# A change to a kernel

A Trainium2 kernel in raw Bass. Each change is traced through the code before it is run; then its result is given, and at the end why.

## The inputs

From the reference program:

~~~python
kernel_name = 'mk_gnn_preln_d2_gnn_r8_9c9a03'
~~~

The reference program's inputs, by name, type and shape:

~~~text
x: float32 [6250, 128]
src: int32 [206250]
dst: int32 [206250]
edge_attr_64: float32 [206250, 64]
L0_gnn_W: float32 [128, 128]
L0_gnn_att_src: float32 [1, 4, 32]
L0_gnn_att_dst: float32 [1, 4, 32]
L0_gnn_bias: float32 [128]
L1_gnn_W1: float32 [320, 256]
L1_gnn_b1: float32 [256]
L1_gnn_W2: float32 [256, 128]
L1_gnn_b2: float32 [128]
~~~

## The kernel

This version passes the check below. Parts that the changes do not touch are left out, as marked.

~~~python
import concourse.bass as bass
from concourse import mybir
from contextlib import ExitStack
F32 = mybir.dt.float32
BF16 = mybir.dt.bfloat16
I32 = mybir.dt.int32
ALU = mybir.AluOpType
ACT = mybir.ActivationFunctionType
AX = mybir.AxisListType
ENG = mybir.EngineType
P = 128
N = 6250
D = 128
E = 206250
DE = 64
HID = 256
H = 4
DH = D // H
NT = -(-N // P)
NLAST = N - (NT - 1) * P
NPAD = NT * P
T = -(-E // P)
ELAST = E - (T - 1) * P
BT = 26
NB = T // BT
TG = 124
NG = T // TG
TP = T + BT
RB = 28
GW = D + H
XC = D + 2 * H
MW = DH + 2
BIG = 1e30
EPS = 1e-5
SLOPE = 0.2
NC = 7
NCH = NT // NC
# ... lines 38 to 43 left out
NTURN = NPAIR // SB
XROWS = NPAIR * GR
FILLR = 4 * P
NFILL = -(-(XROWS - E) // FILLR)
# ... lines 48 to 50 left out
RK = CK // NT
# ... lines 52 to 54 left out
def gnn(nc, x, src, dst, ea, W, asrc, adst, bias, W1, b1, W2, b2, out):
    h_tab = nc.dram_tensor("h_tab", (NPAD, GW), F32).ap()
# ... lines 57 to 63 left out
    with ctx:
        WORDS = 53120
        arena = ctx.enter_context(nc.sbuf_tensor("arena", [P, WORDS], F32))
        PSB = [ctx.enter_context(nc.psum_tensor(f"bank{i}", [P, CK], F32)) for i in range(8)]
        def sem(name):
            if name not in sems:
                sems[name] = ctx.enter_context(nc.semaphore(name))
            return sems[name]
        class Region:
            def __init__(self, start, end=WORDS):
                self.at, self.end = start, end
            def __call__(self, shape, dt=F32, parts=P):
# ... lines 76 to 87 left out
                self.at += words
                assert self.at <= self.end, (self.at, self.end)
# ... lines 90 to 96 stand in the diff
        run0, rend, eps = K([NT]), K([NT], I32, 1), K([1])
        mean, rstd = K([NT]), K([NT])
        w1n, w1e, w2_sb = K([2, HID]), K([HID]), K([2, D])
        biasB, b2B, b1r = K([D]), K([D]), K([HID], F32, 1)
        tri, band = K([P], BF16), K([2 * BT + 1], BF16)
        tri27, col27, row26 = K([BT], F32, BT + 1), K([BT + 1], F32, BT + 1), K([1], F32, BT + 1)
# ... lines 103 to 114 stand in the diff
        Z0 = Y.at
        S = Region(X0, Y0)
# ... lines 117 to 121 left out
        S = Region(X0 + 3 * NG * P * 2)
# ... lines 123 to 125 left out
        S = Region(Z0)
        isrc, dE, nE = S([TP], I32), S([TP]), S([TP])
# ... lines 128 to 135 stand in the diff
        CF, CB, cin = S([H, BT + 1], F32, 1), S([H, BT], F32, 1), S([2, H, BT], F32, 1)
        y12, ym, R = S([2, H, BT]), S([H, BT]), S([H, BT])
        ZZ, LL, DF, WT = S([3, H, BT]), S([3, H, BT]), S([2, H, BT]), S([2, H, BT])
        ru, fac = S([5, H], F32, 1), S([H])
        Qt = Region(X0, Y0)([NT + 1, 3, HID], BF16)
        S = Region(Y1)
        hs, xi, t1, x1c, sqm, h2, h2T = (S([NC, D]) for _ in range(7))
        den, rec, m7, v7 = S([NC, H]), S([NC, H]), S([NC]), S([NC])
# ... lines 144 to 150 stand in the diff
        accB, XR, OHp = S([NT, XW]), S([NS, CP, PR * XW]), S([SB, PR, P])
        ohTp, hp, hid = S([2, PR, P], BF16), S([2, PR, HID]), S([2, PR, XW])
# ... lines 153 to 171 stand in the diff
                bin_row[0:1, bass.ds(b * RB, count)], engines=[engine], min_val=0, max_val=NT - 1,
                skip_runtime_bounds_check_because="a node's tile, clamped at 0")[1]
# ... lines 174 to 178 left out
        def _(sp):
# ... lines 180 to 187 left out
                sp.dma_start(xr[r0:r0 + FILLR, :].rearrange("(p j) w -> p j w", p=P), zfill).then_inc(sem("filled"), 16)
# ... lines 189 to 191 left out
            with sp.Fori(0, NT) as b:
# ... lines 193 to 195 left out
                sp.wait_ge(sem("filled"), 16 * NFILL + 16 * b)
                sp.dma_start(xr[bass.ds(r, GR), :].rearrange("(p j) w -> p j w", p=P), zfill[:, 0:2, :]).then_inc(sem("filled"), 16)
            sp.wait_ge(sem("pb_out"), 16)
# ... lines 199 to 205 stand in the diff
                    sp.wait_ge(sem("x1_ready"), c)
                sp.dma_start(hs, rows(h_tab)[:, :, 0:D]).then_inc(sem("hs_in"), 16)
# ... lines 208 to 211 left out
                sp.dma_start(p_tab[:, c * NC * 3 * HID:(c + 1) * NC * 3 * HID], flat(Pst)).then_inc(sem("p_out"), 16)
# ... lines 213 to 252 left out
            sp.wait_ge(sem("stored"), 16 * (NCH + 1))
        @block.gpsimd
        def _(pool):
            M = nc.gpsimd
            M.memset(rI[:, :, (NG - 1) * P:], -1).then_inc(sem("ipad"), 1)
            M.memset(xs[:, NT - 1, :], 0.0).then_inc(sem("xpad"), 1)
            M.memset(ident, 0.0).then_inc(sem("c0"), 1)
            pool.wait_ge(sem("c0"), 1)
            M.affine_select(out=ident, in_=ident, compare_op=ALU.not_equal, fill=1.0, base=0,
# ... lines 262 to 273 stand in the diff
            M.memset(zfill[:, :, HID:XW], -1.0).then_inc(sem("zf_ready"), 1)
            M.memset(aT[:, NT, :], 0.0).then_inc(sem("aT0"), 1)
            M.memset(acc, 0.0).then_inc(sem("acc_done"), 1)
            for m in (tri, tri27):
                M.memset(m, 1.0).then_inc(sem("c1"), 1)
            for m in (band, col27, row26):
                M.memset(m, 0.0).then_inc(sem("c1"), 1)
            pool.wait_ge(sem("c1"), 5)
            M.affine_select(out=tri, in_=tri, compare_op=ALU.is_gt, fill=0.0, base=0, pattern=[[1, P]], channel_multiplier=-1).then_inc(sem("c1"), 1)
            M.affine_select(out=tri27, in_=tri27, compare_op=ALU.is_gt, fill=0.0, base=0, pattern=[[1, BT]], channel_multiplier=-1).then_inc(sem("c1"), 1)
            M.affine_select(out=row26, in_=row26, compare_op=ALU.not_equal, fill=1.0, base=-BT, pattern=[[0, 1]], channel_multiplier=1).then_inc(sem("c1"), 1)
            M.memset(band[:, BT:BT + 1], 1.0).then_inc(sem("c1"), 1)
            M.memset(col27[:, BT:BT + 1], 1.0).then_inc(sem("c1"), 1)
            M.iota(dump, pattern=[[0, 1]], base=XROWS, channel_multiplier=1, allow_small_or_imprecise_dtypes=True).then_inc(sem("c1"), 1)
            pool.wait_ge(sem("c1"), 11)
            M.affine_select(out=tri27, in_=tri27, compare_op=ALU.not_equal, fill=1.0, base=-BT, pattern=[[0, BT]], channel_multiplier=1).then_inc(sem("c1"), 1)
            pool.wait_ge(sem("hx_used"), NCH)
            M.iota(k256, pattern=[[GR, PBJ]], base=0, channel_multiplier=GR * PBJ,
                   allow_small_or_imprecise_dtypes=True).then_inc(sem("k256_ready"), 1)
# ... lines 293 to 305 stand in the diff
                for q in range(2):
                    gather(i, q)
            pool.wait_ge(sem("filled"), 16 * (NFILL + NT))
# ... lines 309 to 318 left out
        def _(act):
            A = nc.scalar
# ... lines 321 to 331 left out
            act.dma_start(w1n[:, 0, :], W1[0:D, :]).then_inc(sem("w1_in"), 16)
            act.dma_start(w1n[:, 1, :], W1[D:2 * D, :]).then_inc(sem("w1_in"), 16)
            act.dma_start(w1e[0:DE, :], W1[2 * D:, :]).then_inc(sem("w1_in"), 16)
            act.dma_start(w1e[DE:P, :], W1[2 * D:, :]).then_inc(sem("w1_in"), 16)
            act.dma_start(w2_sb, W2.rearrange("(k p) f -> p k f", p=P)).then_inc(sem("w1_in"), 16)
            act.dma_start(biasB, bias.partition_broadcast(P)).then_inc(sem("w1_in"), 16)
            act.dma_start(b2B, b2.partition_broadcast(P)).then_inc(sem("w1_in"), 16)
            act.dma_start(b1r, b1.rearrange("(a n) -> a n", a=1)).then_inc(sem("w1_in"), 16)
            act.wait_ge(sem("xc_ready"), 1)
# ... lines 341 to 347 stand in the diff
                A.activation(flat(hcT[:, 0:4, :]), PSB[0][:], ACT.Copy)
                A.activation(flat(hcT[:, 4:NC, :]), PSB[1][:, 0:(NC - 4) * P], ACT.Copy).then_inc(sem("hcT_ready"), 1)
                act.wait_ge(sem("hx_ready"), c + 1)
                A.activation(aT[:, bass.ds(c * NC, NC), :], hx[:, :, D:], ACT.Copy).then_inc(sem("hx_used"), 1)
                act.dma_start(h_tab[bass.ds(c * (NC * P), NC * P), :].rearrange("(n p) f -> p n f", p=P),
# ... lines 353 to 380 stand in the diff
                act.wait_ge(sem("v_sum"), c + 1)
                A.activation(m7, v7, ACT.Sqrt, bias=eps, scale=1.0 / D).then_inc(sem("s_ready"), 1)
                act.wait_ge(sem("h2T_ps"), c + 1)
                A.activation(flat(h2T[:, 0:4, :]), PSB[0][:], ACT.Copy)
                A.activation(flat(h2T[:, 4:NC, :]), PSB[1][:, 0:(NC - 4) * P], ACT.Copy).then_inc(sem("h2T_ready"), 1)
# ... lines 386 to 454 left out
        def _(dve):
            V = nc.vector
            k = [0]
            def link(ins):
                k[0] += 1
                ins.then_inc(sem("dve_prep"), 1)
                dve.wait_ge(sem("dve_prep"), k[0])
# ... lines 462 to 473 left out
            V.tensor_tensor(xs, xs, rstd.unsqueeze(2).to_broadcast([P, NT, D]), ALU.subtract).then_inc(sem("xc_ready"), 1)
# ... lines 475 to 478 left out
                V.tensor_copy(dE[:, g * TG:(g + 1) * TG], v[:, 1, :])
                V.tensor_copy(nE[:, g * TG:(g + 1) * TG], v[:, 2, :]).then_inc(sem("eT_used"), 1)
# ... lines 481 to 487 stand in the diff
            V.tensor_copy(wx, PSB[4][:, 0:XC]).then_inc(sem("wx_ready"), 1)
            dve.wait_ge(sem("std_ready"), 1)
# ... lines 490 to 498 left out
                    dve.wait_ge(sem("hx_used"), c)
# ... lines 500 to 512 left out
                dve.wait_ge(sem("rows_ps"), 2 * j + 2)
# ... lines 514 to 565 left out
            link(V.tensor_tensor(pbc, cnt[:, 6, :].unsqueeze(1).to_broadcast([P, PBJ, NT]),
                                 k256.unsqueeze(2).to_broadcast([P, PBJ, NT]), ALU.is_le))
            link(V.tensor_reduce(pbf, pbc, AX.X, ALU.add))
# ... lines 569 to 670 stand in the diff
                a = acc[:, c * NC:(c + 1) * NC, :].rearrange("p n (h m) -> p n h m", h=H)
                hv = lambda v: v.rearrange("p n (h o) -> p n h o", h=H)
                wide = lambda v: v.unsqueeze(3).to_broadcast([P, NC, H, DH])
                link(V.tensor_tensor(den, a[:, :, :, DH], a[:, :, :, DH + 1], ALU.add))
# ... lines 675 to 705 left out
            def targets(i, q, first=False):
                b, n = 2 * i + q, 2 * i + q + 1
                B = b * BT
                hi = hiE[:, bass.ds(B, BT)]
                V.tensor_tensor(oh49[:, q, :, :], hi.unsqueeze(2).to_broadcast([P, BT, NT]),
                                iota49.unsqueeze(1).to_broadcast([P, BT, NT]), ALU.is_equal).then_inc(sem("b49_ready"), 1)
# ... lines 712 to 716 left out
                V.scalar_tensor_tensor(Rb[:, q, :, HID], hi, -float(P), srcE[:, bass.ds(B, BT)], ALU.mult, ALU.add)
                def hotb(t):
# ... lines 719 to 725 stand in the diff
                    if not (first and q == 0 and j < 2):
                        dve.wait_ge(sem("main_done"), 2 * Gp - 2)
                    V.tensor_copy(EAT[:, (j + q) % 2, :], PSB[4][:, 0:P]).then_inc(sem("ea_out"), 1)
                def rank(m):
                    lo, hi_ = m * RK, min((m + 1) * RK, BT)
                    dve.wait_ge(sem("rk_ps"), 3 * b + m + 1)
                    V.tensor_tensor(t49[:, lo:hi_, :], PSB[5 + m % 2][:, 0:(hi_ - lo) * NT].rearrange("p (t b) -> p t b", b=NT),
                                    oh49[:, q, lo:hi_, :], ALU.mult).then_inc(sem("rk_used"), 1)
# ... lines 734 to 777 left out
            def add_up(g, m, reg):
                dve.wait_ge(sem("seg_ps"), g + 1)
                dve.wait_ge(sem("accB_done"), g + 1)
                a = flat(accB[:, bass.ds(reg, 1), :])
                V.tensor_tensor(a, a, PSB[4 + m % 2][:, 0:XW], ALU.add).then_inc(sem("accB_done"), 1)
            def sources(i, first=False):
                regs = pair_bins(ENG.DVE, i)
# ... lines 785 to 793 left out
            regs = pair_bins(ENG.DVE, NTURN)
# ... lines 795 to 799 left out
            for c in range(NCH):
# ... lines 801 to 809 left out
                V.tensor_tensor(flat(fo2[:, 0:4, :]), flat(fo[:, 0:4, :]), PSB[4][:], ALU.add)
# ... lines 811 to 817 stand in the diff
                    pe.wait_ge(sem("eT_used"), g - 1)
# ... lines 819 to 824 left out
            pe.matmul(PSB[4][:, D:XC], w_sb, attb, start=True, stop=True).then_inc(sem("wx_ps"), 1)
# ... lines 826 to 845 left out
                pe.matmul(PSB[2][0:1, 0:hi - lo], last127, dE[:, lo:hi], start=True, stop=True).then_inc(sem("rows_ps"), 1)
                pe.matmul(PSB[3][0:1, 0:hi - lo], last127, tmpr[:, lo:hi], start=True, stop=True).then_inc(sem("rows_ps"), 1)
# ... lines 848 to 855 left out
            def count(b, s, start=False, stop=False):
                pe.wait_ge(sem("oh49_ready"), b + 1)
                for m in range(3):
                    lo, hi = m * RK, min((m + 1) * RK, BT)
# ... lines 860 to 863 left out
            with pe.Fori(1, NB // 2 - 1) as i:
                for q in range(2):
# ... lines 866 to 919 stand in the diff
                    last = pe.transpose(PSB[j // 4][:, (j % 4) * P:(j % 4 + 1) * P], h2[:, j, :], ident)
                last.then_inc(sem("h2T_ps"), 1)
                pe.wait_ge(sem("h2T_ready"), c + 1)
                for j in range(NC):
# ... lines 924 to 927 left out
                    pe.matmul(PSB[2 + n % 6][:, 0:HID], ones[0:1, :], b1r, start=False, stop=True).then_inc(sem("pq_ps"), 1)
            def targets(i, q, first=False, final=False):
                b, n = 2 * i + q, 2 * i + q + 1
                B = b * BT
                regs = bins(ENG.PE, b, BT)
                def turn(t):
# ... lines 934 to 940 stand in the diff
                        pe.wait_ge(sem("ea_out"), b * (BT // 2) + j)
                    pe.transpose(PSB[4][:, 0:P], flat(EAb[:, q, 2 * j:2 * j + 2, :]), ident).then_inc(sem("eaT_ps"), 1)
# ... lines 943 to 955 left out
                def rank(m):
                    lo, hi = m * RK, min((m + 1) * RK, BT)
# ... lines 958 to 1020 left out
            def sources(i, first=False):
                regs = pair_bins(ENG.PE, i)
# ... lines 1023 to 1033 left out
            regs = pair_bins(ENG.PE, NTURN)
# ... lines 1035 to 1069 left out
~~~

## The check

Each version is built for the chip and then run in the instruction-level simulator with its race detector on. The run must end, and the outputs must be finite and agree with the reference within bounds. A version can fail by a data race, a semaphore race, a deadlock, NaN or inf, wrong values, a read of memory that it has not written, or a refusal by the build. The simulator fills memory that was never written with NaN and refuses most reads of bytes that still belong to an earlier tile.

## Change 1, to the kernel above

~~~diff
--- before.py
+++ after.py
@@ -90,7 +90,7 @@
                 return v
         K = Region(0)
         ident, ones, iota = K([P]), K([P]), K([2 * P])
-        identb, onesb, iota49 = K([P], BF16), K([P], BF16), K([NT], BF16)
+        identb, onesb, iota49, iotab = K([P], BF16), K([P], BF16), K([NT], BF16), K([2 * P], BF16)
         srcE, dBE = K([TP]), K([TP])
         hiE, lastE = K([TP], BF16), K([TP], BF16)
         bin_row = K([(NB + 1) * RB], I32, 1)
@@ -103,12 +103,13 @@
         dump = K([1])
         X0 = K.at
         X = Region(X0)
-        G, OH = X([2, BT, GW]), X([2, BT, 2 * P])
+        G, OHb = X([2, BT, GW]), X([2, BT, 2 * P], BF16)
+        X([6500])
         Y0 = X.at
         Y = Region(Y0)
         acc = Y([NT + 1, H * MW])
         Y1 = Y.at
-        aT = Y([NT + 1, 2 * H])
+        aT, aT3 = Y([NT + 1, 2 * H]), Y([NT + 1, 3, 2 * H], BF16)
         s1E, s2E = Y([TP], BF16), Y([TP], BF16)
         thruF, thruB, contN = Y([TP], BF16, 1), Y([TP], BF16, 1), Y([TP], F32, 1)
         zfill = Y([FILLR // P, XW])
@@ -128,8 +129,8 @@
         lastr, lflag, tmpr = S([TP], F32, 1), S([TP], F32, 1), S([TP])
         irow = isrc
         S = Region(Z0)
-        ohT, msg, idx = S([2, 2 * P]), S([BT, H, MW]), S([2, BT], I32)
-        abS, vE, isl4 = S([BT, 2 * H]), S([H, BT]), S([H, BT])
+        aRes, ohT, OH, msg, idx = S([NT + 1, 2 * H]), S([2, 2 * P], BF16), S([4, 2 * P]), S([BT, H, MW]), S([2, BT], I32)
+        abS, vE, isl4 = S([2, BT, 2 * H]), S([H, BT]), S([H, BT])
         rb, FT, BK = S([P + 1], F32, H * BT), S([P], F32, H * BT), S([P], F32, H * BT)
         resF, resB = S([H, BT + 1], F32, 1), S([H, BT], F32, 1)
         rowF, rowB = S([H, BT + 1], F32, 1), S([H, BT], F32, 1)
@@ -144,7 +145,7 @@
         Pst, res = S([NC, 3, HID], BF16), S([2, 2, HID])
         S = Region(Y0)
         Rb, EAb, EAT = S([2, BT, XW]), S([2, BT, DE]), S([2, P])
-        OHb, ohTb, oh49 = S([4, 2 * P], BF16), S([2, 2 * P], BF16), S([2, BT, NT], BF16)
+        OHr, ohTb, oh49 = S([4, 2 * P], BF16), S([2, 2 * P], BF16), S([2, BT, NT], BF16)
         cnt27, t49, posf, padf, pos = S([2, NT], F32, BT + 1), S([BT, NT]), S([BT]), S([BT]), S([2, BT], I32)
         Pt = Region(X0, Y0)([NT, 3, HID], BF16)
         S = Region(Y0)
@@ -153,19 +154,18 @@
         pbrow = S([NPAIR + 16], I32, 1)
         S = Region(X0, Y0)
         stg, sT, x1b, fo, fo2 = S([NC, HID]), S([NC, HID]), S([NC, D]), S([NC, D]), S([NC, D])
-        ab_ps = PSB[2][:, 0:BT * 2 * H].rearrange("p (t c) -> p t c", c=2 * H)
+        ab_ps = [PSB[j][:, 0:BT // 2 * 3 * 2 * H].rearrange("p (t s c) -> p t s c", s=3, c=2 * H) for j in (2, 7)]
         vT_ps = PSB[5][0:H * BT, 0:P]
         rT_ps = PSB[5][0:H * BT, P:2 * P]
         BE_ps = PSB[6][:, 0:H * BT].rearrange("p (h t) -> p h t", h=H)
         fac_ps = PSB[6][:, 128:128 + H]
-        rows_ps = PSB[7][0:1, 0:2 * H * BT]
-        bc_ps = PSB[7][:, 256:256 + 2 * H * BT].rearrange("p (c h t) -> p c h t", c=2, h=H)
+        rows_ps = PSB[5][0:1, 256:256 + 2 * H * BT]
+        bc_ps = PSB[6][:, 256:256 + 2 * H * BT].rearrange("p (c h t) -> p c h t", c=2, h=H)
         def flat(v):
             d = dims(len(v.shape) - 1)
             return v.rearrange(f"p {d} -> p ({d})") if len(v.shape) > 2 else v
         chunks = [(c, min(c + CK, TP)) for c in range(0, TP, CK)]
         e0 = (NG - 1) * TG * P
-        NCONST = 14
         block = ctx.enter_context(nc.Block())
         def bins(engine, b, count):
             return nc.values_load_multi_w_load_instructions(
@@ -199,7 +199,7 @@
             sp.wait_ge(sem("x_out"), 16)
             sp.wait_ge(sem("filled"), 16 * (NFILL + NT))
             sp.wait_ge(sem("acc_done"), 1 + NB * (BT + 1))
-            sp.wait_ge(sem("expanded"), (NB + 1) * BT)
+            sp.wait_ge(sem("expanded"), NB * BT)
             for c in range(NCH):
                 rows = lambda v: v[c * NC * P:(c + 1) * NC * P, :].rearrange("(n p) f -> p n f", p=P)
                 if c:
@@ -262,12 +262,14 @@
                             pattern=[[-1, P]], channel_multiplier=1).then_inc(sem("c0"), 1)
             M.iota(iota, pattern=[[1, 2 * P]], base=0, channel_multiplier=0,
                    allow_small_or_imprecise_dtypes=True).then_inc(sem("c0"), 1)
+            M.iota(iotab, pattern=[[1, 2 * P]], base=0, channel_multiplier=0,
+                   allow_small_or_imprecise_dtypes=True).then_inc(sem("c0"), 1)
             M.iota(iota49, pattern=[[1, NT]], base=0, channel_multiplier=0,
                    allow_small_or_imprecise_dtypes=True).then_inc(sem("c0"), 1)
             M.memset(ones, 1.0).then_inc(sem("c0"), 1)
             M.memset(onesb, 1.0).then_inc(sem("c0"), 1)
             M.memset(eps, EPS).then_inc(sem("c0"), 1)
-            pool.wait_ge(sem("c0"), 7)
+            pool.wait_ge(sem("c0"), 8)
             M.tensor_copy(identb, ident).then_inc(sem("c0"), 1)
             M.memset(zfill, 0.0).then_inc(sem("zf_ready"), 1)
             pool.wait_ge(sem("zf_ready"), 1)
@@ -293,13 +295,14 @@
             pool.wait_ge(sem("h_out"), 16 * NCH)
             def gather(i, q, first=False):
                 pool.wait_ge(sem("idx_ready"), 2 * i + q + 1)
-                if not first:
-                    pool.wait_ge(sem("msg_ready"), 2 * (2 * i + q - 1))
-                pool.nop(nofuse=True)
-                for t in range(BT):
-                    pool.indirect_dma_start(G[:, q, t, :], None, h_tab,
-                                            bass.IndirectOffsetOnAxis(ap=idx[:, q, t:t + 1], axis=0)
-                                            ).then_inc(sem(f"gath{q}"), 16)
+                for h in range(2):
+                    if not first:
+                        pool.wait_ge(sem("msg_ready"), 2 * (2 * i + q - 2) + h + 1)
+                    pool.nop(nofuse=True)
+                    for t in range(h * (BT // 2), (h + 1) * (BT // 2)):
+                        pool.indirect_dma_start(G[:, q, t, :], None, h_tab,
+                                                bass.IndirectOffsetOnAxis(ap=idx[:, q, t:t + 1], axis=0)
+                                                ).then_inc(sem(f"gath{q}"), 16)
             gather(0, 0, True)
             gather(0, 1, True)
             with pool.Fori(1, NB // 2) as i:
@@ -341,7 +344,7 @@
             act.wait_ge(sem("eT_used"), NG)
             A.activation(sq, xs, ACT.Square).then_inc(sem("sq_ready"), 1)
             act.wait_ge(sem("var_ready"), 1)
-            act.wait_ge(sem("c0"), 8)
+            act.wait_ge(sem("c0"), 9)
             A.activation(rstd, mean, ACT.Sqrt, bias=eps, scale=1.0 / D).then_inc(sem("std_ready"), 1)
             def chunk(c, first=False):
                 act.wait_ge(sem("hT_ps"), c + 1)
@@ -353,28 +356,58 @@
                               hx[:, :, 0:GW]).then_inc(sem("h_out"), 16)
             with act.Fori(0, NCH) as c:
                 chunk(c)
-            def turn_out(b, t):
+            def turn_out(b, t, first=False):
                 act.wait_ge(sem("ohT_ps"), b * BT + t + 1)
-                if t >= 2:
+                if not (first and t < 2):
                     act.wait_ge(sem("expanded"), b * BT + t - 1)
-                A.activation(ohT[:, t % 2, :], PSB[t % 2][:, 0:2 * P], ACT.Copy).then_inc(sem("ohT_ready"), 1)
+                A.activation(ohT[:, t % 2, :], PSB[t % 2][:].bitcast(BF16)[:, 0:2 * P], ACT.Copy).then_inc(sem("ohT_ready"), 1)
+            def widen(b, q, t, first=False):
+                if not (first and t < 4):
+                    act.wait_ge(sem("agg_ready"), b * BT + t - 3)
+                act.wait_ge(sem("oh_ready"), b * BT + t + 1)
+                A.activation(OH[:, (t + 2 * q) % 4, :], OHb[:, q, t, :], ACT.Copy).then_inc(sem("wide_ready"), 1)
+            def chain_isl(b):
+                A.activation(isl4, lastE[:, bass.ds(b * BT, BT)].unsqueeze(1).to_broadcast([P, H, BT]),
+                             ACT.Copy, scale=-BIG).then_inc(sem("isl_ready"), 1)
+            def chain_rb(b):
+                act.wait_ge(sem("rT_ready"), b + 1)
+                A.activation(rb[:, 1:P + 1], rT_ps, ACT.Copy).then_inc(sem("rb_ready"), 1)
+            def chain_exp(b, first=False):
+                act.wait_ge(sem("df_ready"), b + 1)
+                if not first:
+                    act.wait_ge(sem("msg_ready"), 2 * b)
+                A.activation(WT, DF, ACT.Exp).then_inc(sem("wt_ready"), 1)
+                act.wait_ge(sem("ru_ready"), b + 1)
+                A.activation(ru[:, 4, :], ru[:, 3, :], ACT.Exp).then_inc(sem("f_ready"), 1)
+            act.wait_ge(sem("rb_init"), 1)
             for t in range(BT):
-                turn_out(0, t)
-            with act.Fori(0, NB // 2) as i:
+                turn_out(0, t, True)
+            chain_isl(0)
+            chain_rb(0)
+            for t in range(BT):
+                turn_out(1, t)
+            chain_exp(0, True)
+            def batch(b, q, ahead2=True, ahead1=True, first=False):
+                widen(b, q, 0, first)
+                for t in range(BT):
+                    if t < BT - 1:
+                        widen(b, q, t + 1, first)
+                    if ahead2:
+                        turn_out(b + 2, t)
+                    if ahead1 and t == 1:
+                        act.wait_ge(sem("vT_ready"), b + 1)
+                        chain_isl(b + 1)
+                    if ahead1 and t == 3:
+                        chain_rb(b + 1)
+                    if ahead1 and t == 22:
+                        chain_exp(b + 1)
+            batch(0, 0, first=True)
+            batch(1, 1)
+            with act.Fori(1, NB // 2 - 1) as i:
                 for q in range(2):
-                    b = 2 * i + q
-                    A.activation(isl4, lastE[:, bass.ds(b * BT, BT)].unsqueeze(1).to_broadcast([P, H, BT]),
-                                 ACT.Copy, scale=-BIG).then_inc(sem("isl_ready"), 1)
-                    act.wait_ge(sem("expanded"), b * BT + BT)
-                    A.activation(abS, ab_ps, ACT.Copy).then_inc(sem("ab_ready"), 1)
-                    act.wait_ge(sem("rT_ready"), b + 1)
-                    A.activation(rb[:, 1:P + 1], rT_ps, ACT.Copy).then_inc(sem("rb_ready"), 1)
-                    act.wait_ge(sem("df_ready"), b + 1)
-                    A.activation(WT, DF, ACT.Exp).then_inc(sem("wt_ready"), 1)
-                    act.wait_ge(sem("ru_ready"), b + 1)
-                    A.activation(ru[:, 4, :], ru[:, 3, :], ACT.Exp).then_inc(sem("f_ready"), 1)
-                    for t in range(BT):
-                        turn_out(b + 1, t)
+                    batch(2 * i + q, q)
+            batch(NB - 2, 0, ahead2=False)
+            batch(NB - 1, 1, ahead2=False, ahead1=False)
             for c in range(NCH):
                 act.wait_ge(sem("t_cent"), c + 1)
                 A.activation(sqm, t1, ACT.Square).then_inc(sem("sqm_ready"), 1)
@@ -481,7 +514,7 @@
             dve.wait_ge(sem("sq_ready"), 1)
             V.tensor_reduce(mean, sq, AX.X, ALU.add).then_inc(sem("var_ready"), 1)
             dve.wait_ge(sem("w_in"), 48)
-            dve.wait_ge(sem("c0"), 8)
+            dve.wait_ge(sem("c0"), 9)
             V.tensor_scalar(attb[:, 0:H], hm, att[:, 0:1], None, ALU.mult)
             V.tensor_scalar(attb[:, H:], hm, att[:, 1:2], None, ALU.mult).then_inc(sem("attb_ready"), 1)
             dve.wait_ge(sem("wx_ps"), 1)
@@ -569,102 +602,157 @@
             link(V.tensor_scalar(pbf, pbf, float(NT - 1), None, ALU.min))
             V.tensor_copy(pbi, pbf).then_inc(sem("pbi_ready"), 1)
             dve.wait_ge(sem("pb_out"), 16)
-            V.memset(rb, -BIG)
+            V.memset(rb, -BIG).then_inc(sem("rb_init"), 1)
             V.memset(resF, -BIG)
             V.memset(resB, -BIG)
             V.memset(CF, -BIG)
             link(V.memset(cin, -BIG))
+            dve.wait_ge(sem("hx_used"), NCH)
+            dve.wait_ge(sem("aT0"), 1)
+            link(V.tensor_copy(aT3[:, :, 0, :], aT))
+            link(V.tensor_tensor(aRes, aT, aT3[:, :, 0, :], ALU.subtract))
+            link(V.tensor_copy(aT3[:, :, 1, :], aRes))
+            V.tensor_tensor(aT3[:, :, 2, :], aRes, aT3[:, :, 1, :], ALU.subtract).then_inc(sem("aT3_ready"), 1)
             def indices(b, s):
                 V.tensor_scalar(idx[:, s, :], srcE[:, bass.ds(b * BT, BT)], 0.0, None, ALU.max).then_inc(sem("idx_ready"), 1)
-            def hot(b, s, t):
-                V.tensor_scalar(OH[:, s, t, :], iota, dBE[:, bass.ds(b * BT + t, 1)], None, ALU.is_equal).then_inc(sem("oh_ready"), 1)
-            indices(0, 0)
-            for t in range(BT):
-                hot(0, 0, t)
-            def weights(i, q):
-                b, n = 2 * i + q, 2 * i + q + 1
-                B = b * BT
+            def hot(b, s, t, first=False):
+                if not first:
+                    dve.wait_ge(sem("wide_ready"), (b - 2) * BT + t + 1)
+                V.tensor_scalar(OHb[:, s, t, :], iotab, dBE[:, bass.ds(b * BT + t, 1)], None, ALU.is_equal).then_inc(sem("oh_ready"), 1)
+            def logits(b, q, half):
+                dve.wait_ge(sem("expanded"), b * BT + (half + 1) * (BT // 2))
+                V.tensor_reduce(abS[:, q, half * (BT // 2):(half + 1) * (BT // 2), :], ab_ps[half].rearrange("p t s c -> p t c s"),
+                                AX.X, ALU.add).then_inc(sem("ab_out"), 1)
+            def chain(b, q, step, i):
+                n, B = b + 1, b * BT
                 row = lambda v: v[:, bass.ds(B, BT)].unsqueeze(1).to_broadcast([1, H, BT])
-                V.tensor_copy(resF[:, :, 1:], row(thruF))
-                V.tensor_copy(resB[:, :, 0:BT - 1], thruB[:, bass.ds(B, BT - 1)].unsqueeze(1).to_broadcast([1, H, BT - 1]))
-                V.tensor_copy(rowF[:, :, 0:1], CF[:, :, BT:]).then_inc(sem("rres_ready"), 1)
-                dve.wait_ge(sem(f"gath{q}"), 16 * BT * (i + 1))
-                dve.wait_ge(sem("ab_ready"), n)
-                g4 = G[:, q, :, D:GW].rearrange("p t h -> p h t")
-                as4 = abS[:, :, 0:H].rearrange("p t h -> p h t")
-                ad4 = abS[:, :, H:].rearrange("p t h -> p h t")
-                V.tensor_tensor(vE, g4, as4, ALU.max).then_inc(sem("v_ready"), 1)
-                indices(b + 1, 1 - q)
-                V.tensor_tensor(ZZ[:, 0, :, :], g4, ad4, ALU.add)
-                V.tensor_tensor(ZZ[:, 1, :, :], as4, ad4, ALU.add)
-                dve.wait_ge(sem("vT_ready"), n)
-                dve.wait_ge(sem("rb_ready"), n)
-                V.tensor_tensor_scan(FT, rb[:, 0:P], vT_ps, -BIG, ALU.add, ALU.max).then_inc(sem("ft_ready"), 1)
-                dve.wait_ge(sem("ft_ready"), n)
-                V.tensor_tensor_scan(BK[:, ::-1], rb[:, 1:P + 1][:, ::-1], FT[:, ::-1], -BIG, ALU.add, ALU.max).then_inc(sem("bk_ready"), 1)
-                dve.wait_ge(sem("rows_ready"), n)
-                V.tensor_copy(rowF[:, :, 1:], rows_ps[:, 0:H * BT].rearrange("p (h t) -> p h t", h=H))
-                V.tensor_copy(rowB, rows_ps[:, H * BT:].rearrange("p (h t) -> p h t", h=H)).then_inc(sem("row_ready"), 1)
-                dve.wait_ge(sem("row_ready"), n)
-                V.tensor_tensor_scan(flat(CF), flat(resF), flat(rowF), -BIG, ALU.add, ALU.max)
-                V.tensor_tensor_scan(flat(CB)[:, ::-1], flat(resB)[:, ::-1], flat(rowB)[:, ::-1], -BIG, ALU.add, ALU.max).then_inc(sem("carry_ready"), 1)
-                dve.wait_ge(sem("carry_ready"), n)
-                V.tensor_tensor(cin[:, 0, :, :], CF[:, :, 0:BT], row(contN), ALU.add)
-                V.tensor_tensor(cin[:, 1, :, 0:BT - 1], CB[:, :, 1:],
-                                contN[:, bass.ds(B + 1, BT - 1)].unsqueeze(1).to_broadcast([1, H, BT - 1]), ALU.add).then_inc(sem("cin_ready"), 1)
-                dve.wait_ge(sem("bc_ready"), n)
                 col = lambda v: v[:, bass.ds(B, BT)].unsqueeze(1).to_broadcast([P, H, BT])
-                V.tensor_tensor(y12[:, 0, :, :], bc_ps[:, 0, :, :], col(s1E), ALU.add)
-                V.tensor_tensor(y12[:, 1, :, :], bc_ps[:, 1, :, :], col(s2E), ALU.add).then_inc(sem("y_ready"), 1)
-                dve.wait_ge(sem("y_ready"), n)
-                V.tensor_tensor(ym, y12[:, 0, :, :], y12[:, 1, :, :], ALU.max).then_inc(sem("ym_ready"), 1)
-                dve.wait_ge(sem("ym_ready"), n)
-                V.tensor_tensor(R, ym, BE_ps, ALU.max).then_inc(sem("R_ready"), 1)
-                dve.wait_ge(sem("R_ready"), n)
-                V.tensor_tensor(ZZ[:, 2, :, :], R, ad4, ALU.add).then_inc(sem("Z_ready"), 1)
-                V.tensor_tensor(ru[:, 0, :], cin[:, 0, :, 0], abS[0:1, 0, H:], ALU.add).then_inc(sem("r_step"), 1)
-                dve.wait_ge(sem("Z_ready"), n)
-                V.scalar_tensor_tensor(flat(LL), flat(ZZ), SLOPE, flat(ZZ), ALU.mult, ALU.max).then_inc(sem("L_ready"), 1)
-                dve.wait_ge(sem("L_ready"), n)
-                V.tensor_tensor(DF, LL[:, 0:2, :, :], LL[:, 2, :, :].unsqueeze(1).to_broadcast([P, 2, H, BT]), ALU.subtract).then_inc(sem("df_ready"), 1)
-                V.scalar_tensor_tensor(ru[:, 1, :], ru[:, 0, :], SLOPE, ru[:, 0, :], ALU.mult, ALU.max).then_inc(sem("r_step"), 1)
-                dve.wait_ge(sem("r_step"), 4 * b + 2)
-                V.tensor_tensor(ru[:, 2, :], ru[:, 1, :], LL[0:1, 2, :, 0], ALU.subtract).then_inc(sem("r_step"), 1)
-                dve.wait_ge(sem("r_step"), 4 * b + 3)
-                V.tensor_scalar(ru[:, 3, :], ru[:, 2, :], -1e4, None, ALU.max).then_inc(sem("ru_ready"), 1)
-                dve.wait_ge(sem("wt_ready"), n)
-                wt = WT.rearrange("p s h t -> p s t h")
-                V.tensor_copy(msg[:, :, :, DH], wt[:, 0, :, :])
-                V.tensor_tensor(msg[:, :, :, DH + 1], wt[:, 1, :, :],
-                                lastE[:, bass.ds(B, BT)].unsqueeze(2).to_broadcast([P, BT, H]), ALU.mult)
-                dve.wait_ge(sem("f_ready"), n)
-                V.tensor_scalar(ru[:, 2, :], ru[:, 4, :], -1.0, None, ALU.add).then_inc(sem("g_ready"), 1)
-                for lo, hi in ((0, BT // 2), (BT // 2, BT)):
-                    last = V.tensor_tensor(msg[:, lo:hi, :, 0:DH], G[:, q, lo:hi, 0:D].rearrange("p t (h o) -> p t h o", h=H),
-                                           wt[:, 0, lo:hi, :].unsqueeze(3).to_broadcast([P, hi - lo, H, DH]), ALU.mult)
-                    last.then_inc(sem("msg_ready"), 1)
-                regs = bins(ENG.DVE, b, BT)
-                dve.wait_ge(sem("fac_ps"), n)
-                V.tensor_scalar(fac, fac_ps, 1.0, None, ALU.add).then_inc(sem("r_step"), 1)
-                dve.wait_ge(sem("r_step"), 4 * b + 4)
-                a = acc[:, bass.ds(regs[0], 1), :].rearrange("p a (h m) -> p (a h) m", h=H)
-                V.tensor_tensor(a, a, fac.unsqueeze(2).to_broadcast([P, H, MW]), ALU.mult).then_inc(sem("acc_done"), 1)
-                return regs
+                as4 = abS[:, q, :, 0:H].rearrange("p t h -> p h t")
+                ad4 = abS[:, q, :, H:].rearrange("p t h -> p h t")
+                if step == "resets":
+                    V.tensor_copy(resF[:, :, 1:], row(thruF))
+                    V.tensor_copy(resB[:, :, 0:BT - 1], thruB[:, bass.ds(B, BT - 1)].unsqueeze(1).to_broadcast([1, H, BT - 1]))
+                    V.tensor_copy(rowF[:, :, 0:1], CF[:, :, BT:]).then_inc(sem("rres_ready"), 1)
+                elif step == "logits":
+                    g4 = G[:, q, :, D:GW].rearrange("p t h -> p h t")
+                    dve.wait_ge(sem(f"gath{q}"), 16 * BT * (i + 1))
+                    dve.wait_ge(sem("ab_out"), 2 * n)
+                    V.tensor_tensor(vE, g4, as4, ALU.max).then_inc(sem("v_ready"), 1)
+                    V.tensor_tensor(ZZ[:, 0, :, :], g4, ad4, ALU.add)
+                    V.tensor_tensor(ZZ[:, 1, :, :], as4, ad4, ALU.add)
+                elif step == "forward":
+                    dve.wait_ge(sem("vT_ready"), n)
+                    dve.wait_ge(sem("rb_ready"), n)
+                    V.tensor_tensor_scan(FT, rb[:, 0:P], vT_ps, -BIG, ALU.add, ALU.max).then_inc(sem("ft_ready"), 1)
+                elif step == "backward":
+                    dve.wait_ge(sem("ft_ready"), n)
+                    V.tensor_tensor_scan(BK[:, ::-1], rb[:, 1:P + 1][:, ::-1], FT[:, ::-1], -BIG, ALU.add, ALU.max).then_inc(sem("bk_ready"), 1)
+                elif step == "ends":
+                    dve.wait_ge(sem("rows_ready"), n)
+                    dve.wait_ge(sem("rres_ready"), n)
+                    V.tensor_copy(rowF[:, :, 1:], rows_ps[:, 0:H * BT].rearrange("p (h t) -> p h t", h=H))
+                    V.tensor_copy(rowB, rows_ps[:, H * BT:].rearrange("p (h t) -> p h t", h=H)).then_inc(sem("row_ready"), 1)
+                elif step == "carries":
+                    dve.wait_ge(sem("row_ready"), n)
+                    V.tensor_tensor_scan(flat(CF), flat(resF), flat(rowF), -BIG, ALU.add, ALU.max)
+                    V.tensor_tensor_scan(flat(CB)[:, ::-1], flat(resB)[:, ::-1], flat(rowB)[:, ::-1], -BIG, ALU.add, ALU.max).then_inc(sem("carry_ready"), 1)
+                elif step == "come in":
+                    dve.wait_ge(sem("carry_ready"), n)
+                    V.tensor_tensor(cin[:, 0, :, :], CF[:, :, 0:BT], row(contN), ALU.add)
+                    V.tensor_tensor(cin[:, 1, :, 0:BT - 1], CB[:, :, 1:],
+                                    contN[:, bass.ds(B + 1, BT - 1)].unsqueeze(1).to_broadcast([1, H, BT - 1]), ALU.add).then_inc(sem("cin_ready"), 1)
+                elif step == "masked":
+                    dve.wait_ge(sem("bc_ready"), n)
+                    V.tensor_tensor(y12[:, 0, :, :], bc_ps[:, 0, :, :], col(s1E), ALU.add)
+                    V.tensor_tensor(y12[:, 1, :, :], bc_ps[:, 1, :, :], col(s2E), ALU.add).then_inc(sem("y_ready"), 1)
+                elif step == "carried":
+                    dve.wait_ge(sem("y_ready"), n)
+                    V.tensor_tensor(ym, y12[:, 0, :, :], y12[:, 1, :, :], ALU.max).then_inc(sem("ym_ready"), 1)
+                elif step == "maximum":
+                    dve.wait_ge(sem("ym_ready"), n)
+                    V.tensor_tensor(R, ym, BE_ps, ALU.max).then_inc(sem("R_ready"), 1)
+                elif step == "sums":
+                    dve.wait_ge(sem("R_ready"), n)
+                    V.tensor_tensor(ZZ[:, 2, :, :], R, ad4, ALU.add).then_inc(sem("Z_ready"), 1)
+                    V.tensor_tensor(ru[:, 0, :], cin[:, 0, :, 0], abS[0:1, q, 0, H:], ALU.add).then_inc(sem("r_step"), 1)
+                elif step == "leaky":
+                    dve.wait_ge(sem("Z_ready"), n)
+                    V.scalar_tensor_tensor(flat(LL), flat(ZZ), SLOPE, flat(ZZ), ALU.mult, ALU.max).then_inc(sem("L_ready"), 1)
+                    dve.wait_ge(sem("r_step"), 4 * b + 1)
+                    V.scalar_tensor_tensor(ru[:, 1, :], ru[:, 0, :], SLOPE, ru[:, 0, :], ALU.mult, ALU.max).then_inc(sem("r_step"), 1)
+                elif step == "differences":
+                    dve.wait_ge(sem("L_ready"), n)
+                    V.tensor_tensor(DF, LL[:, 0:2, :, :], LL[:, 2, :, :].unsqueeze(1).to_broadcast([P, 2, H, BT]), ALU.subtract).then_inc(sem("df_ready"), 1)
+                    dve.wait_ge(sem("r_step"), 4 * b + 2)
+                    V.tensor_tensor(ru[:, 2, :], ru[:, 1, :], LL[0:1, 2, :, 0], ALU.subtract).then_inc(sem("r_step"), 1)
+                elif step == "floor":
+                    dve.wait_ge(sem("r_step"), 4 * b + 3)
+                    V.tensor_scalar(ru[:, 3, :], ru[:, 2, :], -1e4, None, ALU.max).then_inc(sem("ru_ready"), 1)
+            STEPS = {2: "resets", 7: "logits", 9: "forward", 10: "backward", 12: "ends", 13: "carries", 14: "come in", 16: "masked",
+                     17: "carried", 18: "maximum", 19: "sums", 20: "leaky", 21: "differences", 22: "floor"}
+            wt = WT.rearrange("p s h t -> p s t h")
+            def messages(q, lo, hi):
+                last = V.tensor_tensor(msg[:, lo:hi, :, 0:DH], G[:, q, lo:hi, 0:D].rearrange("p t (h o) -> p t h o", h=H),
+                                       wt[:, 0, lo:hi, :].unsqueeze(3).to_broadcast([P, hi - lo, H, DH]), ALU.mult)
+                last.then_inc(sem("msg_ready"), 1)
             def add_up(b, t, regs):
                 dve.wait_ge(sem("agg_ready"), b * BT + t + 1)
                 dve.wait_ge(sem("acc_done"), b * (BT + 1) + 2 + t)
                 a = flat(acc[:, bass.ds(regs[t], 2), :])
                 V.tensor_tensor(a, a, PSB[3 + t % 2][:, 0:2 * H * MW], ALU.add).then_inc(sem("acc_done"), 1)
-            dve.wait_ge(sem("acc_done"), 1)
-            with dve.Fori(0, NB // 2) as i:
+            def batch(i, q, ahead2=True, ahead1=True):
+                b, n = 2 * i + q, 2 * i + q + 1
+                dve.wait_ge(sem("wt_ready"), n)
+                V.tensor_copy(msg[:, :, :, DH], wt[:, 0, :, :])
+                V.tensor_tensor(msg[:, :, :, DH + 1], wt[:, 1, :, :],
+                                lastE[:, bass.ds(b * BT, BT)].unsqueeze(2).to_broadcast([P, BT, H]), ALU.mult)
+                messages(q, 0, BT // 2)
+                dve.wait_ge(sem("f_ready"), n)
+                V.tensor_scalar(ru[:, 2, :], ru[:, 4, :], -1.0, None, ALU.add).then_inc(sem("g_ready"), 1)
+                regs = bins(ENG.DVE, b, BT)
+                if ahead1:
+                    logits(b + 1, 1 - q, 1)
+                dve.wait_ge(sem("fac_ps"), n)
+                V.tensor_scalar(fac, fac_ps, 1.0, None, ALU.add).then_inc(sem("r_step"), 1)
+                for t in range(BT):
+                    if ahead2:
+                        hot(b + 2, q, t)
+                    if t == 0:
+                        dve.wait_ge(sem("r_step"), 4 * b + 4)
+                        dve.wait_ge(sem("acc_done"), b * (BT + 1) + 1)
+                        a = acc[:, bass.ds(regs[0], 1), :].rearrange("p a (h m) -> p (a h) m", h=H)
+                        V.tensor_tensor(a, a, fac.unsqueeze(2).to_broadcast([P, H, MW]), ALU.mult).then_inc(sem("acc_done"), 1)
+                    if t >= 2:
+                        add_up(b, t - 2, regs)
+                    if t == 5:
+                        messages(q, BT // 2, BT)
+                        if ahead2:
+                            dve.wait_ge(sem(f"gath{q}"), 16 * BT * (i + 1))
+                            indices(b + 2, q)
+                    if ahead1 and t in STEPS:
+                        chain(b + 1, 1 - q, STEPS[t], i + q)
+                    if ahead2 and t == 15:
+                        logits(b + 2, q, 0)
+                add_up(b, BT - 2, regs)
+                add_up(b, BT - 1, regs)
+            indices(0, 0)
+            indices(1, 1)
+            for t in range(BT):
+                hot(0, 0, t, True)
+            logits(0, 0, 0)
+            logits(0, 0, 1)
+            for t in range(BT):
+                hot(1, 1, t, True)
+            logits(1, 1, 0)
+            for t in sorted(STEPS):
+                chain(0, 0, STEPS[t], 0)
+            batch(0, 0)
+            batch(0, 1)
+            with dve.Fori(1, NB // 2 - 1) as i:
                 for q in range(2):
-                    b = 2 * i + q
-                    regs = weights(i, q)
-                    for t in range(BT):
-                        hot(b + 1, 1 - q, t)
-                        if t:
-                            add_up(b, t - 1, regs)
-                    add_up(b, BT - 1, regs)
+                    batch(i, q)
+            batch(NB // 2 - 1, 0, ahead2=False)
+            batch(NB // 2 - 1, 1, ahead2=False, ahead1=False)
             V.memset(Qt[:, NT, :, :], 0.0)
             dve.wait_ge(sem("w1_in"), 16 * 8)
             for c in range(NCH):
@@ -719,7 +807,7 @@
                     g = B + t
                     if not (first and q == 0 and t < 4):
                         dve.wait_ge(sem("bT_ps"), g - 3)
-                    V.tensor_scalar(OHb[:, (t + 2 * q) % 4, :], iota, dBE[:, bass.ds(g, 1)], None, ALU.is_equal).then_inc(sem("ohb_ready"), 1)
+                    V.tensor_scalar(OHr[:, (t + 2 * q) % 4, :], iotab, dBE[:, bass.ds(g, 1)], None, ALU.is_equal).then_inc(sem("ohb_ready"), 1)
                 def ea_out(j):
                     Gp = b * (BT // 2) + j
                     dve.wait_ge(sem("eaT_ps"), Gp + 1)
@@ -811,7 +899,7 @@
                 V.tensor_tensor(flat(fo2[:, 4:NC, :]), flat(fo[:, 4:NC, :]), PSB[5][:, 0:(NC - 4) * D], ALU.add).then_inc(sem("fo_ready"), 1)
         @block.tensor
         def _(pe):
-            pe.wait_ge(sem("c0"), 8)
+            pe.wait_ge(sem("c0"), 9)
             pe.wait_ge(sem("rF_ready"), 1)
             for g in range(NG):
                 if g >= 2:
@@ -866,54 +954,85 @@
                     count(2 * i + q, q)
             count(NB - 2, 0)
             count(NB - 1, 1, stop=True)
-            def turn(b, s, t):
+            def turn(b, s, t, first=False):
                 pe.wait_ge(sem("oh_ready"), b * BT + t + 1)
-                if t >= 2:
+                if not (first and t < 2):
                     pe.wait_ge(sem("ohT_ready"), b * BT + t - 1)
                 for k in range(2):
-                    last = pe.transpose(PSB[t % 2][:, k * P:(k + 1) * P], OH[:, s, t, k * P:(k + 1) * P], ident)
+                    last = pe.transpose(PSB[t % 2][:].bitcast(BF16)[:, k * P:(k + 1) * P], OHb[:, s, t, k * P:(k + 1) * P], identb)
                 last.then_inc(sem("ohT_ps"), 1)
-            def expand(b, t, regs):
+            def expand(b, t, regs, first=False):
                 pe.wait_ge(sem("ohT_ready"), b * BT + t + 1)
+                half, j = divmod(t, BT // 2)
+                if j == 0 and not first:
+                    pe.wait_ge(sem("ab_out"), 2 * b - 1 + half)
                 for k in range(2):
-                    last = pe.matmul(ab_ps[:, t, :], ohT[:, t % 2, k * P:(k + 1) * P],
-                                     flat(aT[:, bass.ds(regs[t] + k, 1), :]), start=(k == 0), stop=(k == 1))
+                    last = pe.matmul(ab_ps[half][:, j, :, :].rearrange("p s c -> p (s c)"), ohT[:, t % 2, k * P:(k + 1) * P],
+                                     flat(aT3[:, bass.ds(regs[t] + k, 1), :, :]), start=(k == 0), stop=(k == 1))
                 last.then_inc(sem("expanded"), 1)
+            HB = H * BT
+            def chain_resets(b):
+                pe.wait_ge(sem("isl_ready"), b + 1)
+                pe.transpose(rT_ps, flat(isl4), ident).then_inc(sem("rT_ready"), 1)
+            def chain_v(b):
+                pe.wait_ge(sem("rb_ready"), b + 1)
+                pe.wait_ge(sem("v_ready"), b + 1)
+                pe.transpose(vT_ps, flat(vE), ident).then_inc(sem("vT_ready"), 1)
+            def chain_ends(b):
+                pe.wait_ge(sem("bk_ready"), b + 1)
+                pe.matmul(rows_ps[:, 0:HB], FT[:, P - 1:P], ident[0:HB, 0:HB], start=True, stop=True)
+                pe.matmul(rows_ps[:, HB:], BK[:, 0:1], ident[0:HB, 0:HB], start=True, stop=True).then_inc(sem("rows_ready"), 1)
+                pe.transpose(flat(BE_ps), BK, ident[0:HB, 0:HB])
+            def chain_carry(b):
+                pe.wait_ge(sem("cin_ready"), b + 1)
+                pe.matmul(flat(bc_ps), ones[0:1, :], flat(cin), start=True, stop=True).then_inc(sem("bc_ready"), 1)
             pe.wait_ge(sem("bins_ready"), 1)
-            pe.wait_ge(sem("aT0"), 1)
+            pe.wait_ge(sem("aT3_ready"), 1)
             pe.wait_ge(sem("hx_used"), NCH)
             regs = bins(ENG.PE, 0, BT)
             for t in range(BT):
-                turn(0, 0, t)
-                expand(0, t, regs)
-            with pe.Fori(0, NB // 2) as i:
+                turn(0, 0, t, True)
+                expand(0, t, regs, True)
+            chain_resets(0)
+            regs = bins(ENG.PE, 1, BT)
+            for t in range(BT):
+                turn(1, 1, t)
+                expand(1, t, regs)
+            chain_v(0)
+            chain_ends(0)
+            chain_carry(0)
+            def batch(b, q, ahead2=True, ahead1=True):
+                if ahead2:
+                    regs = bins(ENG.PE, b + 2, BT)
+                pe.wait_ge(sem("g_ready"), b + 1)
+                pe.wait_ge(sem("wide_ready"), b * BT + 1)
+                pe.matmul(fac_ps, OH[0:1, 2 * q, 0:P], ru[:, 2, :], start=True, stop=True).then_inc(sem("fac_ps"), 1)
+                for t in range(BT):
+                    if ahead2:
+                        turn(b + 2, q, t)
+                        if t:
+                            expand(b + 2, t - 1, regs)
+                    pe.wait_ge(sem("wide_ready"), b * BT + t + 1)
+                    pe.wait_ge(sem("msg_ready"), 2 * b + (1 if t < BT // 2 else 2))
+                    if t >= 2:
+                        pe.wait_ge(sem("acc_done"), b * (BT + 1) + t + 1)
+                    for k in range(2):
+                        last = pe.matmul(PSB[3 + t % 2][:, k * H * MW:(k + 1) * H * MW], OH[:, (t + 2 * q) % 4, k * P:(k + 1) * P],
+                                         flat(msg[:, t, :, :]), start=True, stop=True)
+                    last.then_inc(sem("agg_ready"), 1)
+                    if ahead1:
+                        for at, step in ((2, chain_resets), (7, chain_v), (10, chain_ends), (14, chain_carry)):
+                            if t == at:
+                                step(b + 1)
+                if ahead2:
+                    expand(b + 2, BT - 1, regs)
+            batch(0, 0)
+            batch(1, 1)
+            with pe.Fori(1, NB // 2 - 1) as i:
                 for q in range(2):
-                    b, n = 2 * i + q, 2 * i + q + 1
-                    pe.wait_ge(sem("isl_ready"), n)
-                    pe.transpose(rT_ps, flat(isl4), ident).then_inc(sem("rT_ready"), 1)
-                    pe.wait_ge(sem("rb_ready"), n)
-                    pe.wait_ge(sem("v_ready"), n)
-                    pe.transpose(vT_ps, flat(vE), ident).then_inc(sem("vT_ready"), 1)
-                    HB = H * BT
-                    pe.wait_ge(sem("bk_ready"), n)
-                    pe.matmul(rows_ps[:, 0:HB], FT[:, P - 1:P], ident[0:HB, 0:HB], start=True, stop=True)
-                    pe.matmul(rows_ps[:, HB:], BK[:, 0:1], ident[0:HB, 0:HB], start=True, stop=True).then_inc(sem("rows_ready"), 1)
-                    pe.transpose(flat(BE_ps), BK, ident[0:HB, 0:HB])
-                    pe.wait_ge(sem("cin_ready"), n)
-                    pe.matmul(flat(bc_ps), ones[0:1, :], flat(cin), start=True, stop=True).then_inc(sem("bc_ready"), 1)
-                    regs = bins(ENG.PE, b + 1, BT)
-                    pe.wait_ge(sem("g_ready"), n)
-                    pe.matmul(fac_ps, OH[0:1, q, 0, 0:P], ru[:, 2, :], start=True, stop=True).then_inc(sem("fac_ps"), 1)
-                    for t in range(BT):
-                        turn(b + 1, 1 - q, t)
-                        pe.wait_ge(sem("msg_ready"), 2 * b + (1 if t < BT // 2 else 2))
-                        if t >= 2:
-                            pe.wait_ge(sem("acc_done"), b * (BT + 1) + t + 1)
-                        for k in range(2):
-                            last = pe.matmul(PSB[3 + t % 2][:, k * H * MW:(k + 1) * H * MW], OH[:, q, t, k * P:(k + 1) * P],
-                                             flat(msg[:, t, :, :]), start=True, stop=True)
-                        last.then_inc(sem("agg_ready"), 1)
-                        expand(b + 1, t, regs)
+                    batch(2 * i + q, q)
+            batch(NB - 2, 0, ahead2=False)
+            batch(NB - 1, 1, ahead2=False, ahead1=False)
             for c in range(NCH):
                 pe.wait_ge(sem("h2_ready"), c + 1)
                 for j in range(NC):
@@ -934,7 +1053,7 @@
                     pe.wait_ge(sem("ohb_ready"), B + t + 1)
                     for k in range(2):
                         last = pe.transpose(PSB[t % 2][:].bitcast(BF16)[:, k * P:(k + 1) * P],
-                                            OHb[:, (t + 2 * q) % 4, k * P:(k + 1) * P], identb)
+                                            OHr[:, (t + 2 * q) % 4, k * P:(k + 1) * P], identb)
                     last.then_inc(sem("bT_ps"), 1)
                 def turn_ea(j):
                     if not (first and q == 0 and j == 0):
~~~

### Trace

1. Hunks in order.
 - K gains `iotab` (256 bf16). `NCONST` goes.
 - X holds G, bf16 `OHb`, a 6500-word filler. Y gains `aT3`. Z gains `aRes`, a bf16 `ohT`, a 4-slot fp32 `OH`, a 2-slot `abS`.
 - The later `OHb` is renamed `OHr`.
 - PSUM: `ab_ps` on banks 2 and 7; rows on bank 5; bc on bank 6.
 - SP waits `NB * BT`. Pool: c0 counts, half gathers. ACT: `widen`, `chain_*`. DVE: `chain`, `batch`, `logits`. PE: prologue and `batch` running two batches ahead.

2. Space. K: 512 + 281 + 3276 + 1638 + 1764 + 99 + 98 + 1024 + 512 + 91 + 54 + 1 = 9350 words. X: 6864 + 6656 + 6500 = 20020, against 20176 before, so Y0 moves by 128 − 156 = −28 and every later region at Y0 or Y1 gains room. Y: acc 6800, aT 400, aT3 600, four bf16 rows 3276, contN 1638, zfill 4·XW; XW is left out, about 258, giving 1032. Z0 is about 43116, leaving about 10004 words. The first Z layout takes 6 × 1638 = 9828; the second about 8600. The margin is near 176 words (704 bytes). Rounding inside `Region` is left out. The printed sum fits. Qt takes 50 × 384 = 19200 ≤ 20020; Pt 18816.

3. c0: memset, select, iota, iotab, iota49, ones, onesb, eps make 8, then identb 9. Pool waits 8; printed ACT, DVE and PE waits are 9. Values 0..255 are exact in bf16.

4. `aT3`: DVE waits `hx_used` NCH and `aT0`, then links hi, aRes, mid; lo is written with `aT3_ready`, on which PE waits. Three bf16 parts carry an fp32 value, the one-hot is 0/1, and `logits` sums three fp32 products. Values hold. aRes lies on the first 400 words of `isrc`, whose last readers are left out.

5. ab banks: 13·24 = 312 fp32 columns, one bank each. In the Trainium skill's PSUM page a `first_mm` clears the bits of the whole bank, not data; each tile's k=0 and k=1 are adjacent, so no open group is hit. Reuse: `expand` waits `2 * b - 1 + half`. DVE emits ab_out in the order (0,0),(0,1),(1,0),(1,1),(2,0), so logits(b−1, half) brings exactly 2b−1+half. Is the bank read while written? No: half 0 is read after expanded b·26+13, and the next write to it is gated.

6. OHb slot reuse: hot(b+2,t) waits wide_ready b·26+t+1. Does that cover PE's `turn(b,…)` reading the same slot? ACT passes turn_out(b,t), which waits ohT_ps b·26+t+1, in batch b−2 before widen(b,t). Covered. For b = 0 and 1 the prologue turn_outs precede too.

7. OH ring: tile g uses slot g mod 4, since 26 mod 4 = 2 matches `2 * q`. widen(t) waits agg_ready g−3, the completion of tile g−4. The fac matmul reads slot 2q before tile 0's aggregation on PE, whose matmuls complete in order.

8. Banks 0 and 1: turn waits ohT_ready g−1, the copy of tile g−2; ohT slots wait expanded g−1. Transpose output is bf16 with unit step and even length, legal, with bf16 in and identb.

9. Bank 5: rT is written, ACT reads it, `chain_v` waits rb_ready; DVE forward reads vT, `chain_ends` waits bk_ready; DVE reads rows before g_ready of that batch, which PE awaits before the next `chain_resets`. Bank 6: fac is read before acc_done b·27+2; PE at t=2 waits b·27+3, long before BE at t=10. BE and bc are read before the next g_ready. Columns 0–103, 128–131 and 256–463 are disjoint. No two engines meet in a bank.

10. Prologue liveness. DVE does hot(0), logits(0,0) needing expanded 13, logits(0,1) needing 26, hot(1), logits(1,0) needing 39. PE: turn/expand 0, `chain_resets(0)` on isl 1, turn/expand 1 with ab_out 1 and 2, both already given. ACT: turn_out 0, isl, rb, turn_out 1, exp. Then chain(0) alternates vT, rows, bc with PE and ends in df_ready, wt_ready, f_ready. It moves.

11. Middle trip, batch b. DVE at t waits wide t, from ACT iteration t−1. ACT iteration t waits ohT_ps t, fed by hot t. PE expand t−1 at iteration t needs ACT's copy t−1. PE t=7 needs v_ready from DVE t=7, whose add_up(5) needs PE iteration 5. PE t=10 needs bk_ready at DVE t=10; PE t=14 needs cin_ready at DVE t=14. DVE t=15 logits(b+2,0) needs expand 12, in PE iteration 13. ACT t=22 waits df_ready (DVE t=21) and ru_ready (t=22), after having widened tile 23. No cycle closes.

12. Last trips: NB = 1612/26 = 62. Loop batches are 2..59; ahead2 there reaches 61. Batch 60 runs chain(61), with gath1 at 16·26·31, and logits(61,1). Batch 61 only aggregates. Total expanded is 62·26, matching SP; acc_done is 1 + 62·27.

13. Gathers: half h of batch b waits msg_ready 2(b−2)+h+1, the read of that G half; the logit columns were read earlier on DVE. idx is rewritten only after gath{q} is full, and the next gather waits idx_ready, so no later DMA can fill an earlier wait.

14. DVE recurrences: r_step runs 4b+1..4b+4 with chain(b+1) after fac(b). WT is rewritten only after msg_ready 2(b+1). rb_init covers the memset against ACT. DF, ru[2], FT and BK are rewritten after wt_ready, fac_ps, rows_ready and bc_ready. msg is rewritten after the last add_up, hence after all aggregations. Each same-engine read of a fresh result has a wait, for example `ab_out` 2n before vE and `rres_ready` before the row scans.

15. End of phase: `V.memset(Qt[:, NT…])` lands at X0+18816..19200, inside the filler (13520..20020), not on OHb or G. Any left-out waits on idx_ready or oh_ready, whose totals shrank, cannot be judged.

16. No printed line fails. The riskiest new access is the rewriting of OHb two batches ahead, closed by the wide_ready wait together with ACT's earlier ohT_ps wait. Remaining doubt is the tight arena and unseen readers of the first Z layout. The forecast is a pass.

Verdict before the run: it passes the check (chance of passing: 81 in 100).

### Result

The version failed with a data race.

~~~text
RaceCondition: Single-core race (core 0)
WRITE(arena) without proper synchronization with prior op READ(arena) that updates filled to 1200, but this WRITE only waited on filled >= 416. The prior op is SDMA packets on HWDGE queue of SP (qSPDynamicHW) engines 0,1,2,3,4,5,6,7,8,9,10,11,12,13,14,15 (#77 on engine 0).
Prior Instruction I-110 :  SP DMACopy out=[dt.float32@xr_set:R[SP_tmp_108][[514, 128], [1, 514]], R64[SP_bcreg1_lo:SP_bcreg1_hi]] in=[dt.float32@arena_set+42200:[[53120, 128], [1, 514]], R64[SP_bcreg1_lo:SP_bcreg1_hi]] queue=qSPDynamicHW mode=Copy oob_is_err=True cce_op=AluOpType.bypass single_packet=False ant_dge_precooked=True  update:S[filled]+=16
Current Instruction I-7009 : DVE TensorTensor wait:S[w1_in]>=128 out=[dt.float32@arena_set+42536:[[53120, 128], [1, 28]]] in=[dt.float32@arena_set+29496:[[53120, 128], [34, 28]], dt.float32@arena_set+29497:[[53120, 128], [34, 28]]] op=AluOpType.add  update:S[dve_prep]++1
~~~

## Trying a fix

Queue SP's copy I-110 reads 514 arena words per partition from 42200, `zfill[:, 0:2, :]`, and brings `filled` to 1200. DVE's I-7009 writes `den`, 28 words at 42536, 336 words into that read, knowing only `filled` >= 416, the NFILL = 26 full fills. `den` stands 7 * 896 = 6272 words after Y1, so Y1 is 36264 and `zfill` starts at Y1 + 5936. The inserted `aT3` takes 600 words ahead of `zfill`. Without it `zfill` starts at Y1 + 5336, its two-row read ends at Y1 + 5850, and `den` meets only the later rows, which the covered 26 fills alone read. A repair must keep the first two rows clear of `den` or order DVE after 1200. Placing `aT3` after `zfill` restores the clearance without a new wait.

~~~diff
--- before.py
+++ after.py
@@ -110,8 +110,9 @@
         acc = Y([NT + 1, H * MW])
         Y1 = Y.at
-        aT, aT3 = Y([NT + 1, 2 * H]), Y([NT + 1, 3, 2 * H], BF16)
+        aT = Y([NT + 1, 2 * H])
         s1E, s2E = Y([TP], BF16), Y([TP], BF16)
         thruF, thruB, contN = Y([TP], BF16, 1), Y([TP], BF16, 1), Y([TP], F32, 1)
         zfill = Y([FILLR // P, XW])
+        aT3 = Y([NT + 1, 3, 2 * H], BF16)
         Z0 = Y.at
         S = Region(X0, Y0)
~~~

The first two rows of `zfill` end before `den`, `rec`, `m7` and `v7`, as in the passing kernel, and Z0 keeps its place. The moved `aT3` now shares words with `Pst` and later with `Rb` and `EAb`, but its last readers, the `expand` matmuls, precede the `pq_ps` work on PE and SP's wait on `expanded`. The remaining risk is a later phase, which the first race kept from showing; a pass is likely. Chance of passing: 84 in 100.

The patched version passed the check.

The pass shows that clearing the first two `zfill` rows of `den` cures the race; the patched version was not run on a chip. It adds no wait and keeps the change whole. DVE still does not wait for the tail fills before it writes `den`, so the cure rests on layout. `h2` and `h2T` still share those rows, likely behind SP's `filled` wait; that ordering rests on left-out lines. So, in part, does the order between the last reads of the moved `aT3` and the writes of `Pst`, `Rb` and `EAb`.

## Why change 1 failed

From the Trainium skill on DMA: a transfer has finished only when its full semaphore count has arrived. SP's wait for the whole count does not hold DVE's write of `den`. Before the change the spacing of the regions protected `den`.

On a chip the order is equally absent, and a late fill would copy softmax sums into `xr`. The fills start early, so whether that occurs is unclear; not run.

The trace in hindsight. Step 2 went wrong. It computed that Y0 moves by −28 (−24 once sizes are rounded up to 8 words), concluded that later regions gain room, and stopped at sizes. It never laid `Region(Y1)` over the shifted `zfill`. No step visited `den`; step 15 checked only the `Qt` memset just before it. Step 16's "No printed line fails" was therefore false, and it placed the main risk at `OHb` instead.

The printed code sufficed to see the new overlap, and it shows no wait on `filled` between the last batch and `den`; that no left-out earlier wait covers the tail fills is known from the message. Even unrounded, `zfill` starts at Y1+400+600+3276+1638 = Y1+5914, and two rows of about 257 words reach past Y1+6272.

Step 2's totals are also low: the lines that round sizes are left out, but the addresses in the message fit allocations rounded up to 8 words. Z0 is 43232 in both the failing and the patched version, leaving 9888 words. The six printed TP buffers need 9840, so the margin is at most 48 words, not 176.

To carry over. When a buffer is inserted into a hand-laid arena, recompute the offset of every later buffer against each region that aliases it. For each new overlap in which either access writes, check that the later access is ordered after the earlier one, for instance by its own wait or through a chain of waits. For an engine's write over bytes that a DMA reads, that means after the DMA's full completion count.
